# A change to a kernel

A Trainium2 kernel in Tile. Each change is traced through the code before it is run; then its result is given, and at the end why.

## The kernel

This version passes the check below. Parts that the changes do not touch are left out, as marked.

~~~python
import math
from contextlib import ExitStack
import concourse.bass as bass
import concourse.tile as tile
from concourse import mybir
from concourse._compat import with_exitstack
from concourse.bass import ds
from concourse.masks import make_identity
F32 = mybir.dt.float32
I32 = mybir.dt.int32
AF = mybir.ActivationFunctionType
ALU = mybir.AluOpType
AX = mybir.AxisListType
PSUM = bass.MemoryType.PSUM
DRAM = bass.MemoryType.DRAM
P = 128
CH = 56
JB = 7
S, V = 64, 32
F = S + 3 * V
EPS = 1e-5
NEG = -1.0e30
GR = 8
WN = 64
WC = 3
WM = 32
HW = 42
FAR = 1.0e6
R2, R3 = 1.0 / math.sqrt(2.0), 1.0 / math.sqrt(3.0)
def bc(ap, axis, n):
    ap = ap.unsqueeze(axis)
    shape = list(ap.shape)
    shape[axis] = n
    return ap.to_broadcast(shape)
@with_exitstack
def kernel_body(ctx: ExitStack, tc: tile.TileContext, t: dict, out: bass.AP):
    nc = tc.nc
    vec, act, pe, pool = nc.vector, nc.scalar, nc.tensor, nc.gpsimd
    NP = t["x"].shape[0]
    J = NP // P
    NB = J // JB
# ... lines 42 to 49 stand in the diff
    NBLK = -(-(NP + WN) // WN)
    NW0 = -(-NCH // WC)
    NBLK0 = NP // WM
    const = ctx.enter_context(tc.tile_pool(name="const", bufs=1))
    dram = ctx.enter_context(tc.tile_pool(name="dram", bufs=1, space=DRAM))
    ident = const.tile([P, P], F32, name="ident")
    make_identity(nc, ident)
    before = const.tile([P, P], F32, name="before")
# ... lines 58 to 63 left out
        base=0,
# ... lines 65 to 71 left out
    ones = const.tile([P, 1], F32, name="ones")
# ... lines 73 to 77 left out
    def load(pool_, src, rows, cols, name):
        w = pool_.tile([rows, cols], F32, name=name)
        nc.sync.dma_start(w, src)
        return w
# ... lines 82 to 86 left out
    def load_diag(pool_, src, name, scale=1.0):
# ... lines 88 to 95 left out
    def load_rows(pool_, src, n, name):
        w = pool_.tile([P, n], F32, name=name)
        nc.sync.dma_start(w, src.rearrange("(o n) -> o n", o=1).to_broadcast([P, n]))
        return w
# ... lines 100 to 112 stand in the diff
    }
    with tc.tile_pool(name="prep", bufs=1) as prep:
        n = NIT * CH
# ... lines 116 to 123 left out
        sh = prep.tile([P, n, 4], F32, name="sh")
# ... lines 125 to 152 left out
        with tc.tile_pool(name="prep_ps", bufs=2, space=PSUM) as ps, tc.tile_pool(name="prep_sb", bufs=3) as sb:
            for c in range(0, NCH, 32):
                m = min(32, NCH - c)
                pt = ps.tile([P, P], F32, name="pt")
                pe.transpose(pt[0 : 4 * m, :], y4[:, c : c + m, :].rearrange("p c i -> p (c i)"), ident)
# ... lines 158 to 167 stand in the diff
    win0G = const.tile([WM, NW0], I32, name="win0G")
    win0F = const.tile([P, NW0], F32, name="win0F")
    win0S = const.tile([P, NW0], I32, name="win0S")
    lane0 = const.tile([P, 1], F32, name="lane0")
    head = const.tile([P, 1], F32, name="head")
    with tc.tile_pool(name="win", bufs=1) as sb, tc.tile_pool(name="winp", bufs=1, space=PSUM) as ps:
# ... lines 174 to 184 left out
        one = sb.tile([1, P], F32, name="one")
        vec.memset(one, 1.0)
        first = sb.tile([1, NW], F32, name="first")
        vec.tensor_copy(first, d[0:1, :].rearrange("p (w c) -> p w c", c=GR // 2)[:, :, 0])
        pb = ps.tile([P, NW], F32, name="pb")
# ... lines 190 to 196 stand in the diff
            vec.tensor_scalar(winF[q, :], pair[q, :, h], lane[q, :], None, ALU.add)
        vec.tensor_copy(winX, winF)
        r = sb.tile([P, NCH], F32, name="r")
        vec.tensor_sub(
            r.rearrange("p (w c) -> p w c", c=GR // 2), d.rearrange("p (w c) -> p w c", c=GR // 2), bc(base, 2, GR // 2)
# ... lines 202 to 213 left out
        pe.matmul(pn, s, ones, start=True, stop=True)
# ... lines 215 to 217 left out
        b0 = sb.tile([1, NW0], F32, name="b0")
# ... lines 219 to 221 left out
        K = tab_n[0]
        vec.memset(hi[0][:, 0:K], -FAR)
        vec.tensor_copy(hi[0][:, K:], b0[:, 0 : NW0 - K])
        step, i = K, 0
# ... lines 226 to 243 left out
        nb = sb.tile([P, NW0], F32, name="nb")
# ... lines 245 to 248 left out
        far = sb.tile([P, NW0], F32, name="far")
        vec.tensor_scalar(far, bd, -FAR, None, ALU.mult)
        vec.tensor_add(win0F, nb, far)
        row = sb.tile([P, NW0], F32, name="row")
# ... lines 253 to 258 left out
        for q in range(WC):
# ... lines 260 to 267 left out
            vec.tensor_tensor(a[:, q:NCH:WC], bq, bd[:, 0:m], ALU.max)
        vec.tensor_scalar(r, d, float(NP - 1), None, ALU.is_lt)
        vec.tensor_mul(a, a, r)
# ... lines 271 to 276 stand in the diff
            pe.transpose(pt[0:m, :], d[:, c : c + m], ident)
            dt = sb.tile([P, P], F32, name="dt")
            vec.tensor_copy(dt[0:m, :], pt[0:m, :])
            nc.sync.dma_start(late0[c : c + m, :], dt[0:m, :])
        vec.tensor_reduce(s, a, AX.X, ALU.max)
        pe.matmul(pn, s, ones, start=True, stop=True)
# ... lines 283 to 300 left out
        pt = ps.tile([P, 4, P], F32, name="pt", bufs=3)
        pe.transpose(pt[0:S, 0, :], x[:, j, 0:S], ident)
        pe.transpose(pt[0 : 3 * V, 1, :], x[:, j, S:F], ident)
        xt = sb.tile([P, 2, P], F32, name="xt")
# ... lines 305 to 324 left out
        ft = sb.tile([P, 2, JB, F], F32, name="ft")
        for j in range(JB):
            xt = transposed(sb, ps, xn, j)
            po = ps.tile([P, 2, F], F32, name="po")
# ... lines 329 to 334 left out
    def pre(sb, ps, l, w, b, by_node):
# ... lines 336 to 338 left out
        ft = sb.tile([P, JB, F], F32, name="ft1")
        sk = sb.tile([P, JB, 192], F32, name="sk")
        for j in range(JB):
            xt = transposed(sb, ps, x, j)
            po = ps.tile([P, 512], F32, name="po")
# ... lines 344 to 351 left out
            else:
                act.copy(ft[:, j, :], po[:, 0:F])
                act.copy(sk[:, j, 0:sw], po[:, F : F + sw])
        s = slice(b * JB, (b + 1) * JB)
        nc.sync.dma_start(node_rows(feat[l + 1][0:NP, :])[:, s, :], ft)
# ... lines 357 to 395 stand in the diff
        tb = tables_of(sb, 0, b).rearrange("p k j (h w) -> p k (j h) w", h=4)
        mx = sb.tile([P, JB * 4], F32, name="mx")
        vec.tensor_reduce(mx, tb[:, :, :, 41].rearrange("p k m -> p m k"), AX.X, ALU.max)
        sc = sb.tile([P, K, JB * 4], F32, name="sc")
# ... lines 400 to 417 left out
            po = ps.tile([P, 512], F32, name="po")
# ... lines 419 to 424 left out
        o, _ = summed(sb, ps, l, w, b)
# ... lines 426 to 456 left out
    def products(sb, f, w, sh, y, tp, G, cross=True):
        fs, fv = f[:, :, 0:S], f[:, :, S:F].rearrange("p g (i c) -> p g i c", i=3)
        vb = tp[:, :, (96 if cross else 97) :].rearrange("p g (i c) -> p g i c", i=3)
        def ws(lo, n):
            return w[:, :, lo : lo + n]
        def wv(lo):
            return bc(w[:, :, lo : lo + V], 2, 3)
        if w is None:
            vec.tensor_mul(tp[:, :, 0:S], fs, y.to_broadcast([P, G, S]))
            vec.tensor_mul(vb[:, :, :, S : S + V], fv, bc(y.to_broadcast([P, G, V]), 2, 3))
            ts = fs
        else:
            u = f
            if y is not None:
                u = sb.tile([P, G, F], F32, name="u_y0", bufs=1)
                vec.tensor_mul(u, f, y.to_broadcast([P, G, F]))
            vec.tensor_mul(tp[:, :, 0:S], u[:, :, 0:S], ws(0, S))
            uv = u[:, :, S:F].rearrange("p g (i c) -> p g i c", i=3)
            vec.tensor_mul(vb[:, :, :, S : S + V], uv, wv(128))
            ts = sb.tile([P, G, S], F32, name="u_ts", bufs=1)
            vec.tensor_mul(ts, fs, ws(S, S))
        vec.tensor_mul(vb[:, :, :, 0:S], bc(ts, 2, 3), bc(sh[:, :, 0:3], 3, S))
        d = sb.tile([P, G, 3, V], F32, name="u_d", bufs=1)
        vec.tensor_mul(d, fv, bc(sh[:, :, 0:3], 3, V))
        vec.tensor_add(d[:, :, 0, :], d[:, :, 0, :], d[:, :, 1, :])
        if w is None:
            vec.tensor_add(tp[:, :, S:96], d[:, :, 0, :], d[:, :, 2, :])
        else:
            vec.tensor_add(d[:, :, 0, :], d[:, :, 0, :], d[:, :, 2, :])
            vec.tensor_mul(tp[:, :, S:96], d[:, :, 0, :], ws(160, V))
        if not cross:
            return
        if w is not None:
            q = sb.tile([P, G, 3, V], F32, name="u_q", bufs=1)
            vec.tensor_mul(q, fv, wv(192))
        else:
            q = fv
        e = sb.tile([P, G, 3, V], F32, name="u_e", bufs=1)
        vec.tensor_mul(d[:, :, 0:2, :], q[:, :, 1:3, :], bc(sh[:, :, 2:4], 3, V))
        vec.tensor_mul(d[:, :, 2, :], q[:, :, 0, :], bc(sh[:, :, 1], 2, V))
        vec.tensor_mul(e[:, :, 0, :], q[:, :, 2, :], bc(sh[:, :, 1], 2, V))
        vec.tensor_mul(e[:, :, 1:3, :], q[:, :, 0:2, :], bc(sh[:, :, 2:4], 3, V))
        vec.tensor_sub(vb[:, :, :, 96:128], d, e)
    def gather(o, table, idx):
        pool.indirect_dma_start(
            out=o,
            out_offset=None,
            in_=table,
            in_offset=bass.IndirectOffsetOnAxis(ap=idx, axis=0),
        )
# ... lines 507 to 509 left out
        same = sb.tile([P, GR, P], F32, name="same")
        vec.tensor_tensor(same, r, bc(idx, 2, P), ALU.is_equal)
        return same
    def scatter_rows(sb, same, idx_f, scat, g, G):
        m = sb.tile([P, G, P], F32, name="earlier", bufs=1)
        vec.tensor_mul(m, same, bc(before, 1, G))
        k = sb.tile([P, G], F32, name="n_earlier", bufs=1)
        vec.tensor_reduce(k, m, AX.X, ALU.add)
        vec.tensor_scalar(k, k, 0.0, None, ALU.is_equal)
        s = slice(g * G, (g + 1) * G)
        r = sb.tile([P, G], F32, name="row", bufs=1)
# ... lines 521 to 614 stand in the diff
        e = sb.tile([P, H * P], F32, name="e", bufs=3)
        for h in range(2):
            nc.sync.dma_start(e[h * S : (h + 1) * S, :], e_at(h))
        same = same_rows(sb, srow, src)
# ... lines 619 to 629 left out
            on = sb.tile([P, H, 2, WN], F32, name="on")
# ... lines 631 to 633 left out
            pt = ps.tile([P, 512], F32, name="ph", bufs=1)
# ... lines 635 to 637 left out
        ph = ps.tile([P, H * P], F32, name="ph", bufs=1)
        pe.matmul(ph, w["w1"], e, start=True, stop=True)
        hid = sb.tile([P, H * P], F32, name="hid")
# ... lines 641 to 654 left out
        for c in range(GR):
            pa = ps.tile([P, 480], F32, name="pa", bufs=2)
# ... lines 657 to 659 left out
            pool.indirect_dma_start(
                out=tabs[1][(g * GR + c) % K][:, :],
                out_offset=bass.IndirectOffsetOnAxis(ap=scat[:, c : c + 1], axis=0),
                in_=o,
# ... lines 664 to 711 stand in the diff
            ai = sb.tile([P, 1], I32, name="ai")
            vec.tensor_copy(ai, at)
            vec.tensor_scalar(at, at, float(WN), None, ALU.add)
# ... lines 715 to 726 stand in the diff
    def crossed(o, x, n, eng):
        b = x.rearrange("p c i (j k) -> p c (i j) k", k=V)
        for k, (p, q) in enumerate(((7, 5), (2, 6), (3, 1))):
            eng.tensor_tensor(o[:, 0:n, k, 96:P], b[:, 0:n, p, :], b[:, 0:n, q, :], ALU.subtract)
    class Window0:
        def __init__(self, w, sb, ps, n, yr, at, gi, y, rows, ids, node_idx, dst, tps):
            self.w, self.sb, self.ps, self.n = w, sb, ps, n
            self.yr, self.at = yr, at
            self.gi, self.y, self.ids, self.node_idx, self.dst = gi, y, ids, node_idx, dst
            self.rows, self.tps = rows, tps
        def load(self):
            sb, n = self.sb, self.n
            self.f = sb.tile([P, WC, F], F32, name="f", bufs=5)
            self.fw = sb.tile([WM, F], F32, name="fw", bufs=5)
            for c in range(n):
                yield gather(self.f[:, c, :], feat[0][:, :], self.gi[:, c : c + 1])
            gather(self.fw, feat[1][:, :], self.node_idx)
            self.dn = sb.tile([P, WC * P], self.dst.dtype, name="dn", bufs=3)
            nc.sync.dma_start(self.dn[:, 0 : n * P], self.dst.to_broadcast([P, n * P]))
        def masks(self):
            sb, e = self.sb, self.n * P
            self.on = sb.tile([P, WC * P], F32, name="on", bufs=3)
# ... lines 749 to 753 left out
            self.row = sb.tile([P, HW], F32, name="row", bufs=10)
# ... lines 755 to 758 left out
        def weights(self):
            n, w = self.n, self.w
            self.wy = self.ps.tile([P, 4, 512], F32, name="wy", bufs=1)
            half, c0 = self.at
            for c in range(n):
                for i in range(4):
                    q = slice(i * 32, (i + 1) * 32)
                    pe.matmul(
                        self.wy[:, i, c * F : (c + 1) * F],
                        self.yr[q, (c0 + c) * P : (c0 + c + 1) * P],
                        w["rbf"][q, half, :],
                        start=True,
                        stop=True,
                    )
# ... lines 773 to 780 left out
            x = self.sb.tile([P, WC, 3, 3 * V], F32, name="x1", bufs=2)
# ... lines 782 to 792 left out
            x = self.sb.tile([P, WC, 3, 3 * V], F32, name="x2", bufs=2)
# ... lines 794 to 808 left out
            self.xt[c] = self.sb.tile([P, 4, P], F32, name="xt", bufs=3)
# ... lines 810 to 832 left out
            self.sc = sb.tile([P, WC, 4], F32, name="sc", bufs=2)
# ... lines 834 to 865 left out
        def sums(self, c):
            if c == 0:
                self.pa = self.ps.tile([P, 481], F32, name="m", bufs=1)
            pe.matmul(self.pa, self.p[:, c * P : (c + 1) * P], self.m2[:, c, 0:481], start=c == 0, stop=c == self.n - 1)
            if c == self.n - 1:
                self.a = self.sb.tile([P, 481], F32, name="a", bufs=4)
                act.copy(self.a, self.pa)
# ... lines 873 to 902 left out
        def write(self, table):
            pool.indirect_dma_start(
                out=table[:, :],
                out_offset=bass.IndirectOffsetOnAxis(ap=self.rows, axis=0),
                in_=self.row,
                in_offset=None,
            )
# ... lines 910 to 925 left out
    def edge_loop0(w, res):
        with tc.tile_pool(name="sb0", bufs=1) as sb, tc.tile_pool(name="ps0", bufs=1, space=PSUM) as ps:
            def rotating(name, k, first):
                ts = [sb.tile([P, WC, 512], F32, name=f"{name}{i}") for i in range(k)]
                for x in ts:
                    vec.memset(x[:, :, 480:512], 0.0)
                    if first:
                        vec.memset(x[:, :, 480:481], first)
# ... lines 934 to 945 stand in the diff
                    return lambda *_: iter(())
            ws, yr = [], None
            with tc.manual_schedule():
                for s in range(NW0 + 10):
                    def at(lag):
# ... lines 951 to 1014 left out
            si = io.tile([P, CH], I32, name="si")
# ... lines 1016 to 1026 left out
            gi = sb.tile([WM, 1], I32, name="gi")
            vec.tensor_copy(gi, at_[0:WM, :])
            ri = sb.tile([P, 1], I32, name="ri")
# ... lines 1030 to 1077 left out
    def resident(wp):
        si = wp.tile([P, NIT, CH], I32, name="r_src")
        nc.sync.dma_start(si, t["src_col"].rearrange("(a p) c -> p a c", p=P))
        sf = wp.tile([P, NCH], F32, name="r_srcf")
        vec.tensor_copy(sf, si.rearrange("p a c -> p (a c)"))
        di = wp.tile([P, NIT, CH], I32, name="r_dst")
# ... lines 1084 to 1098 stand in the diff
        vec.tensor_copy(y5[:, :, 4:5], y5[:, :, 0:1])
        return {
            "src": si.rearrange("p a c -> p (a c)"),
            "srcf": sf,
            "rel": rel,
            "y": y5,
        }
# ... lines 1106 to 1113 stand in the diff
                "beta_s": load_rows(wp, t["L0_gnn_beta_s"], S, "beta_s"),
                "s": [load(wp, t["L0_gnn_Ws_src"], S, S, "ws_src"), load(wp, t["L0_gnn_Ws_dst"], S, S, "ws_dst")],
# ... lines 1116 to 1145 left out
            pt = ps.tile([P, 4, P], F32, name="pt", bufs=3)
# ... lines 1147 to 1149 left out
            po = ps.tile([P, 2, F], F32, name="po")
# ... lines 1151 to 1163 left out
            vec.tensor_scalar(cs[S:96, :], cs[S:96, :], R3, None, ALU.mult)
            vec.tensor_scalar(cv[96:P, :], cv[96:P, :], R2, None, ALU.mult)
            vec.tensor_scalar(ls, ls, cs, 0.5, ALU.mult, ALU.mult)
            vec.tensor_scalar(lv, lv, cv, 0.5, ALU.mult, ALU.mult)
# ... lines 1168 to 1174 stand in the diff
        w1, w2 = {1: ("W_fc1", "W_fc2"), 2: ("Wfc1", "Wfc2"), 3: ("fc_w1", "fc_w2")}[l]
        nin, wn = (16, 192) if l == 2 else (64, 224)
        a = wp.tile([2 * nin, P], F32, name="w1")
        vec.memset(a, 0.0)
        b = wp.tile([P, wn], F32, name="w2")
# ... lines 1180 to 1186 stand in the diff
        if l != 2:
            vec.tensor_scalar(b[:, 192:224], b[:, 192:224], R2, None, ALU.mult)
        return {"w1": a, "w2": b, "nin": nin, "hs": {1: 1.0, 2: 0.25, 3: 0.125}[l]}
    def out_weights(wp, l):
        n = f"L{l}_gnn_"
        if l == 1:
            os = load_scaled(wp, t[n + "W_out_s"], 96, 96, "os", 1.0 / 32.0)
            ov = load_scaled(wp, t[n + "W_out_v"], P, V, "ov", 1.0 / 32.0)
            return [(0, 96, os, 0, True, True)] + [(96 + i * P, P, ov, 96 + i * V, True, True) for i in range(3)]
# ... lines 1196 to 1199 left out
        rows = 448 if l == 2 else 640
# ... lines 1201 to 1203 left out
        def put(row, src, lo, scale=None):
# ... lines 1205 to 1217 left out
        def vectors(row, a, b, i, sign=1.0):
            put(row, wv[a:b, :], vat + i * V, None if sign == 1.0 else sign)
        scalars(0, 0, S)
# ... lines 1221 to 1237 stand in the diff
    def node_weights(wp, l):
        s8, s32 = 0.125, 1.0 / math.sqrt(32.0)
        fs, fv, ks, kv, a, b = {
# ... lines 1241 to 1250 left out
    for l in (1, 2, 3):
        with tc.tile_pool(name=f"w{l}", bufs=1) as wp:
            with tc.tile_pool(name=f"nodes{l}", bufs=2) as sb, tc.tile_pool(
                name=f"nodes{l}p", bufs=2, space=PSUM
            ) as ps:
# ... lines 1256 to 1267 left out
                for b in range(NB):
                    if l == 1:
                        post0(sb, ps, w0, b)
                    elif l == 2:
                        post_gated(sb, ps, 1, wo, b)
# ... lines 1273 to 1279 stand in the diff
        wo = out_weights(wp, 3)
        for b in range(NB):
            post_gated(sb, ps, 3, wo, b)
            s = slice(b * JB, (b + 1) * JB)
# ... lines 1284 to 1303 left out
    def padded(a, rows, value=0):
# ... lines 1305 to 1335 left out
    res = np.empty((n, F), got.dtype)
    res[:, order] = got[:n]
    return res
~~~

## The check

Each version is built for the chip and then run in the instruction-level simulator with its race detector on. The run must end, and the outputs must be finite and agree with the reference within bounds. A version can fail by a data race, a semaphore race, a deadlock, NaN or inf, wrong values, a read of memory that it has not written, or a refusal by the build. The simulator fills memory that was never written with NaN and refuses most reads of bytes that still belong to an earlier tile. Tile gives a tile its slot at its first write; tiles of one tag take their slots in the order in which the code first writes them, while other ready work may be reordered; a deadlock over slots is found when the kernel is built.

## Change 1, to the kernel above

~~~diff
--- before.py
+++ after.py
@@ -42,8 +42,7 @@
     E = t["src_row"].shape[1]
     NIT = E // (P * CH)
     TRASH = NP
-    ZR = -(-(NP + P) // (NIT * P))
-    NROWS = NIT * ZR * P
+    NROWS = NP + P
     NCH = NIT * CH
     NG = NCH // GR
     NW = 2 * NG
@@ -100,13 +99,14 @@
     late = dram.tile([NIT * P, CH], F32, name="late")
     sh_l1 = dram.tile([NIT * P, CH * 4], F32, name="sh_l1")
     late0 = dram.tile([NCH, P], F32, name="late0")
+    late0e = dram.tile([NIT * P, CH], F32, name="late0e")
     y_rows = dram.tile([NCH * 4, P], F32, name="y_rows")
     feat = [dram.tile([NROWS if i in (1, 2) else NP, F], F32, name=f"feat{i}") for i in range(5)]
     skip_w = {1: 192, 2: 160, 3: 192}
     skip = {l: dram.tile([NP, w], F32, name=f"skip{l}") for l, w in skip_w.items()}
     tab_n = {0: 2, 1: 3, 2: 2, 3: 2}
-    tab_w = {0: HW, 1: 480, 2: 449, 3: 640}
-    tab_r = {0: 4 * (NP + P), 1: NROWS, 2: NROWS, 3: NROWS}
+    tab_w = {0: HW, 1: 480, 2: 161, 3: 160}
+    tab_r = {0: 4 * (NP + P), 1: NROWS, 2: 4 * (NP + P), 3: 4 * (NP + P)}
     tabs = {
         l: [dram.tile([tab_r[l], tab_w[l]], F32, name=f"tab{l}_{k}") for k in range(tab_n[l])]
         for l in range(4)
@@ -158,10 +158,11 @@
                 yt = sb.tile([P, P], F32, name="yt")
                 act.copy(yt[0 : 4 * m, :], pt[0 : 4 * m, :])
                 nc.sync.dma_start(y_rows[4 * c : 4 * (c + m), :], yt[0 : 4 * m, :])
-    winS = const.tile([WN, NW], I32, name="winS")
     winX = const.tile([P, NG], I32, name="winX")
     winF = const.tile([P, NG], F32, name="winF")
     iota_n = const.tile([P, WN], F32, name="iota_n")
+    zeros = const.tile([P, 2560], F32, name="zeros")
+    vec.memset(zeros, 0.0)
     lane = const.tile([P, 1], F32, name="lane")
     todo = const.tile([1, 1], I32, name="todo")
     todo0 = const.tile([1, 1], I32, name="todo0")
@@ -190,7 +191,6 @@
         pe.matmul(pb, one, first, start=True, stop=True)
         base = sb.tile([P, NW], F32, name="base")
         vec.tensor_copy(base, pb)
-        vec.tensor_scalar(winS, base[0:WN, :], lane[0:WN, :], None, ALU.add)
         pair = base.rearrange("p (g h) -> p g h", h=2)
         for h in range(2):
             q = slice(h * WN, (h + 1) * WN)
@@ -271,6 +271,7 @@
         vec.tensor_scalar(d, d, FAR, None, ALU.add)
         vec.tensor_mul(d, d, a)
         vec.tensor_scalar(d, d, -FAR, None, ALU.add)
+        nc.sync.dma_start(late0e.rearrange("(a p) c -> p a c", p=P), d.rearrange("p (a c) -> p a c", a=NIT))
         for c in range(0, NCH, P):
             m = min(P, NCH - c)
             pt = ps.tile([P, P], F32, name="pt")
@@ -357,39 +358,48 @@
         nc.sync.dma_start(node_rows(skip[l])[:, s, :], sk[:, :, 0:sw])
     def tables_of(sb, l, b):
         k = tab_n[l]
-        w = tab_w[l] if l else 4 * HW
-        tb = sb.tile([P, k, JB, w], F32, name="tb", bufs=2 if l == 0 else 1)
+        h = 1 if l == 1 else 4
+        tb = sb.tile([P, k, JB, h * tab_w[l]], F32, name="tb", bufs=2 if l == 0 else 1)
         for i in range(k):
-            view = tabs[l][i][0 : NP if l else 4 * NP, :].rearrange("(p j) w -> p j w" if l else "(p j h) w -> p j (h w)", p=P, j=J)
+            view = tabs[l][i][0 : h * NP, :].rearrange("(p j h) w -> p j (h w)", p=P, j=J)
             eng = nc.sync if i % 2 else nc.scalar
             eng.dma_start(tb[:, i], view[:, b * JB : (b + 1) * JB, :])
         return tb
     def summed(sb, ps, l, w, b):
         tb = tables_of(sb, l, b)
-        for i in range(1, tab_n[l]):
-            vec.tensor_add(tb[:, 0], tb[:, 0], tb[:, i])
+        if l == 2:
+            x = sb.tile([P, JB, 449], F32, name="x2")
+            a, c = (tb[:, i].rearrange("p j (h w) -> p j h w", h=4) for i in range(2))
+            vec.tensor_add(x[:, :, 0:160], a[:, :, 0, 0:160], c[:, :, 0, 0:160])
+            vec.tensor_add(x[:, :, 448], a[:, :, 0, 160], c[:, :, 0, 160])
+            q = x[:, :, 160:448].rearrange("p j (h w) -> p j h w", h=3)
+            vec.tensor_add(q, a[:, :, 1:4, 0:96], c[:, :, 1:4, 0:96])
+        else:
+            for i in range(1, tab_n[l]):
+                vec.tensor_add(tb[:, 0], tb[:, 0], tb[:, i])
+            x = tb[:, 0]
         o = sb.tile([P, JB, 192], F32, name="sums")
         for j in range(JB):
             po = ps.tile([P, 512], F32, name="po")
-            xs, n = [], 0
+            xs_, n = [], 0
             for k in range(0, len(w), 4):
                 part = w[k : k + 4]
                 pt = ps.tile([P, 4, P], F32, name="pt", bufs=3)
                 for q, (lo, m, *_) in enumerate(part):
-                    pe.transpose(pt[0:m, q, :], tb[:, 0, j, lo : lo + m], ident)
+                    pe.transpose(pt[0:m, q, :], x[:, j, lo : lo + m], ident)
                 xt = sb.tile([P, 4, P], F32, name=f"st{k}")
                 if all(m == P for _, m, *_ in part):
                     act.copy(xt[:, 0 : len(part), :], pt[:, 0 : len(part), :])
                 else:
                     for q, (lo, m, *_) in enumerate(part):
                         act.copy(xt[0:m, q, :], pt[0:m, q, :])
-                xs += [xt[0:m, q, :] for q, (lo, m, *_) in enumerate(part)]
-            for x, (lo, m, m_w, at, first, last) in zip(xs, w):
+                xs_ += [xt[0:m, q, :] for q, (lo, m, *_) in enumerate(part)]
+            for xt, (lo, m, m_w, at, first, last) in zip(xs_, w):
                 c = m_w.shape[-1]
-                pe.matmul(po[:, at : at + c], x, m_w, start=first, stop=last)
+                pe.matmul(po[:, at : at + c], xt, m_w, start=first, stop=last)
                 n = max(n, at + c)
             vec.tensor_copy(o[:, j, 0:n], po[:, 0:n])
-        return o, tb[:, 0, :, tab_w[l] - 1]
+        return o, x[:, :, 448] if l == 2 else None
     def post0(sb, ps, w, b):
         x = X[:, b * JB : (b + 1) * JB, :]
         K = tab_n[0]
@@ -521,94 +531,199 @@
         vec.tensor_scalar(r, idx_f[:, s], trash, None, ALU.subtract)
         vec.tensor_mul(r, r, k)
         vec.tensor_scalar(scat[:, s], r, trash, None, ALU.add)
-    def blocks(l):
-        if l == 3:
-            return 13 * V, [
-                [(8, 1, 5, 0)],
-                [(1, 1, 3, 160), (6, 1, 2, 256)],
-                [(0, 1, 3, 320), (5, 2, 2, 416)],
-                [(1, 1, 2, 480), (4, 1, 3, 544)],
-            ]
-        return 10 * V, [[(5, 1, 5, 0)], [(1, 1, 3, 160)], [(0, 1, 3, 256)], [(1, 1, 2, 352), (4, 1, 1, 416)]]
-    def group23(l, w, sb, ps, g, gi, rel, y, e_at, sc):
-        K = tab_n[l]
-        wn = 192 if l == 2 else 224
-        nin = w["nin"]
-        H = GR // 2
-        f = sb.tile([P, GR, F], F32, name="f", bufs=3)
-        for c in range(GR):
-            gather(f[:, c, :], feat[l + 1][:, :], gi[:, c : c + 1])
-        e = sb.tile([2 * nin, H * P], F32, name="e", bufs=3)
-        for h in range(2):
-            nc.sync.dma_start(e[h * nin : (h + 1) * nin, :], e_at(h))
-        on = sb.tile([P, GR, WN], F32, name="on")
-        vec.tensor_tensor(on, bc(rel, 2, WN), bc(iota_n, 1, GR), ALU.is_equal)
-        oy = sb.tile([P, GR, 4, WN], F32, name="oy")
-        vec.tensor_mul(oy, bc(on, 2, 4), bc(y, 3, WN))
-        ph = ps.tile([P, H * P], F32, name="ph", bufs=1)
-        pe.matmul(ph, w["w1"], e, start=True, stop=True)
-        hid = sb.tile([P, H * P], F32, name="hid")
-        act.activation(hid, ph, AF.Silu, scale=w["hs"])
-        ww = sb.tile([P, GR, wn], F32, name="ww")
-        for c in range(0, H, 2):
-            pw = [ps.tile([P, 2, wn], F32, name="pw", bufs=3) for h in range(2)]
-            for k in range(2):
-                for h in range(2):
-                    q = slice(h * S, (h + 1) * S)
-                    pe.matmul(pw[h][:, k, :], hid[q, (c + k) * P : (c + k + 1) * P], w["w2"][q, :], start=True, stop=True)
-            for h in range(2):
-                act.copy(ww[:, h * H + c : h * H + c + 2, :], pw[h])
-        n, parts = blocks(l)
-        pr = sb.tile([P, GR, n], F32, name="pr")
-        fs, fv = f[:, :, 0:S], f[:, :, S:F].rearrange("p g (i c) -> p g i c", i=3)
-        pb = pr.rearrange("p g (b c) -> p g b c", c=V)
-        lo = 8 if l == 3 else 5
-        vec.tensor_mul(pr[:, :, lo * V : lo * V + S], fs, ww[:, :, 0:S])
-        vec.tensor_mul(pr[:, :, V : V + S], fs, ww[:, :, S : 2 * S])
-        vec.tensor_mul(pb[:, :, lo + 2 : lo + 5, :], fv, bc(ww[:, :, 128:160], 2, 3))
-        vec.tensor_mul(pb[:, :, 3:5, :], fv[:, :, 0:3:2, :], bc(ww[:, :, 160:192], 2, 2))
-        vec.tensor_mul(pb[:, :, 0, :], fv[:, :, 1, :], ww[:, :, 160:192])
-        if l == 3:
-            vec.tensor_mul(pb[:, :, 5:8, :], fv, bc(ww[:, :, 192:224], 2, 3))
-        nb = 1 if l == 2 else 2
-        pa = ps.tile([P, nb, 512], F32, name="pa", bufs=2)
-        for c in range(H):
-            for i in range(4):
-                for q, (b0, step, m, at) in enumerate(parts[i]):
-                    bank, col = (at // 320, at % 320) if l == 3 else (0, at)
-                    first = c == 0 and q == 0 and (i == 0 or (l == 3 and i == 2))
-                    for h in range(2):
-                        pe.matmul(
-                            pa[h * WN : (h + 1) * WN, bank, col : col + m * V],
-                            oy[:, h * H + c, i, :],
-                            pb[:, h * H + c, b0 : b0 + (m - 1) * step + 1 : step, :],
-                            start=first,
-                            stop=c == H - 1,
-                            skip_group_check=True,
-                        )
+    class Pair23:
+        BLOCKS = {
+            2: (10, [[(5, 1, 5)], [(0, 1, 3)], [(1, 1, 3)], [(1, 1, 2), (4, 1, 1)]]),
+            3: (13, [[(8, 1, 5)], [(2, 1, 5)], [(0, 1, 5)], [(1, 1, 3), (5, 2, 2)]]),
+        }
+        def __init__(self, l, w, sb, ps, ns, gi, rel, y, e_at, rows, prs):
+            self.l, self.w, self.sb, self.ps, self.ns = l, w, sb, ps, ns
+            self.gi, self.rel, self.y, self.e_at, self.rows, self.prs = gi, rel, y, e_at, rows, prs
+            self.n = sum(ns)
+            self.halves = [h for h in range(2) if ns[h]]
+        def load(self):
+            sb, nin = self.sb, self.w["nin"]
+            self.f = sb.tile([P, 2 * WC, F], F32, name="f", bufs=4)
+            self.e = sb.tile([2 * nin, WC * P], F32, name="e", bufs=4)
+            for h in self.halves:
+                nc.sync.dma_start(self.e[h * nin : (h + 1) * nin, 0 : self.ns[h] * P], self.e_at(h))
+            for c in range(self.n):
+                yield gather(self.f[:, c, :], feat[self.l + 1][:, :], self.gi[:, c : c + 1])
+        def hidden(self):
+            w, m = self.w, self.ns[0] * P
+            ph = self.ps.tile([P, 512], F32, name="pp", bufs=2)
+            k = len(self.halves) * w["nin"]
+            pe.matmul(ph[:, 0:m], w["w1"][0:k, :], self.e[0:k, 0:m], start=True, stop=True)
+            self.hid = self.sb.tile([P, WC * P], F32, name="hid", bufs=2)
+            act.activation(self.hid[:, 0:m], ph[:, 0:m], AF.Silu, scale=w["hs"])
+        def weights(self):
+            w = self.w["w2"]
+            wn = w.shape[-1]
+            self.ww = self.ps.tile([P, 2 * WC, 256], F32, name="ww", bufs=2)
+            for c in range(self.ns[0]):
+                for h in self.halves:
+                    if c < self.ns[h]:
+                        q = slice(h * S, (h + 1) * S)
+                        o = self.ww[:, h * WC + c, 0:wn]
+                        pe.matmul(o, self.hid[q, c * P : (c + 1) * P], w[q, :], start=True, stop=True)
+            if self.l == 2:
+                self.wy = self.sb.tile([P, 2 * WC, 96], F32, name="wy", bufs=2)
+                for c in range(self.n):
+                    act.activation(self.wy[:, c, :], self.ww[:, c, 0:96], AF.Copy, scale=self.y[:, c, 0:1])
+        def places(self):
+            n = self.n
+            self.oy = oy = self.sb.tile([P, 2 * WC, P], F32, name="oy", bufs=3)
+            oy4 = oy.rearrange("p c (i m) -> p c i m", i=4)[:, 0:n]
+            eq = (bc(self.rel, 2, WM), bc(iota_n[:, 0:WM], 1, n), ALU.is_equal)
+            if self.l == 2:
+                vec.tensor_tensor(oy4[:, :, 0, :], *eq)
+                vec.tensor_mul(oy4[:, :, 1:4, :], bc(oy4[:, :, 0, :], 2, 3), bc(self.y[:, :, 1:4], 3, WM))
+            else:
+                on = self.sb.tile([P, 2 * WC, WM], F32, name="on", bufs=2)
+                vec.tensor_tensor(on[:, 0:n], *eq)
+                vec.tensor_mul(oy4, bc(on[:, 0:n], 2, 4), bc(self.y, 3, WM))
+        def products(self):
+            l, n = self.l, self.n
+            self.pr = next(self.prs)
+            pr = self.pr[:, 0:n]
+            f, ww = self.f[:, 0:n], self.ww[:, 0:n]
+            fs, fv = f[:, :, 0:S], f[:, :, S:F].rearrange("p g (i c) -> p g i c", i=3)
+            lo = 8 if l == 3 else 5
+            pb = pr[:, :, 0 : (lo + 5) * V].rearrange("p g (b c) -> p g b c", c=V)
+            wy = ww if l == 3 else self.wy[:, 0:n]
+            def pairs(b0, b1, y, w):
+                vec.tensor_mul(pb[:, :, b0 : b1 + 1 : b1 - b0, :], fv[:, :, 0:3:2, :], bc(w, 2, 2))
+                vec.tensor_mul(pb[:, :, y, :], fv[:, :, 1, :], w)
+            vec.tensor_mul(pr[:, :, lo * V : (lo + 2) * V], fs, wy[:, :, 0:S])
+            vec.tensor_mul(pb[:, :, lo + 2 : lo + 5, :], fv, bc(wy[:, :, S:96], 2, 3))
+            if l == 3:
+                vec.tensor_mul(pr[:, :, 2 * V : 4 * V], fs, ww[:, :, 96:160])
+                pairs(6, 7, 0, ww[:, :, 160:192])
+                pairs(1, 4, 5, ww[:, :, 192:224])
+            else:
+                vec.tensor_mul(pr[:, :, V : 3 * V], fs, ww[:, :, 96:160])
+                pairs(0, 4, 3, ww[:, :, 160:192])
+        def sums(self, h):
+            nb, parts = self.BLOCKS[self.l]
+            m = nb * V + (self.l == 2)
+            pa = self.ps.tile([P, 512], F32, name="pp", bufs=2)
+            for c in range(self.ns[h]):
+                q = h * WC + c
+                pe.matmul(pa[:, 0:m], self.oy[:, q, :], self.pr[:, q, 0:m], start=c == 0, stop=c == self.ns[h] - 1)
+            if h == 0:
+                self.o = [None] * 2
+            o = self.o[h] = self.sb.tile([P, tab_w[self.l]], F32, name="o", bufs=8)
+            for i, ps_ in enumerate(parts):
+                q, at = slice(i * WM, (i + 1) * WM), 0
+                for b0, step, k in ps_:
+                    e = k * V + (self.l == 2 and i == 0)
+                    if step == 1:
+                        act.copy(o[q, at : at + e], pa[q, b0 * V : b0 * V + e])
+                    else:
+                        x = pa[q, 0 : nb * V].rearrange("p (b c) -> p b c", c=V)
+                        act.copy(o[q, at : at + e].rearrange("p (b c) -> p b c", c=V), x[:, b0 : b0 + (k - 1) * step + 1 : step, :])
+                    at += k * V
+        def write(self, h, op=ALU.bypass):
+            pool.indirect_dma_start(
+                out=tabs[self.l][h][:, :],
+                out_offset=bass.IndirectOffsetOnAxis(ap=self.rows[h], axis=0),
+                in_=self.o[h],
+                in_offset=None,
+                compute_op=op,
+            )
+    def edge_loop23(l, w, res):
+        ft = {2: "es16T", 3: "ef64T"}[l]
+        def rotating(sb, k):
+            nb = Pair23.BLOCKS[l][0]
+            ts = [sb.tile([P, 2 * WC, nb * V + (l == 2)], F32, name=f"pr{i}") for i in range(k)]
             if l == 2:
-                for h in range(2):
-                    pe.matmul(
-                        pa[h * WN : (h + 1) * WN, 0, 448:449],
-                        on[:, h * H + c, :],
-                        ones,
-                        start=False,
-                        stop=c == H - 1,
-                        skip_group_check=True,
-                    )
-        o = sb.tile([P, tab_w[l]], F32, name="o")
-        if l == 3:
-            act.copy(o.rearrange("p (a b) -> p a b", a=2), pa[:, :, 0:320])
-        else:
-            act.copy(o, pa[:, 0, 0:449])
-        for h in range(2):
-            pool.indirect_dma_start(
-                out=tabs[l][h % K][:, :],
-                out_offset=bass.IndirectOffsetOnAxis(ap=sc[h], axis=0),
-                in_=o[h * WN : (h + 1) * WN, :],
-                in_offset=None,
-                compute_op=ALU.add,
-            )
+                for x in ts:
+                    vec.memset(x[:, :, nb * V : nb * V + 1], 1.0)
+            while True:
+                yield from ts
+        with tc.tile_pool(name=f"sb{l}", bufs=1) as sb, tc.tile_pool(name=f"ps{l}", bufs=1, space=PSUM) as ps:
+            prs = rotating(sb, 3)
+            if l == 2:
+                for i in range(8):
+                    o = sb.tile([P, tab_w[l]], F32, name="o", bufs=8)
+                    vec.memset(o, 0.0)
+            xs = []
+            NPAIR = -(-NW0 // 2)
+            with tc.manual_schedule():
+                for s in range(NPAIR + 4):
+                    if s < NPAIR:
+                        c0 = s * 2 * WC
+                        ns = [max(0, min(WC, NCH - c0 - h * WC)) for h in range(2)]
+                        q = slice(c0, c0 + sum(ns))
+                        def e_at(h, c0=c0, ns=ns):
+                            c = c0 + h * WC
+                            return t[ft][:, c * P : (c + ns[h]) * P]
+                        rows = [win0S[:, 2 * s + h : 2 * s + h + 1] for h in range(2) if ns[h]]
+                        xs.append(Pair23(l, w, sb, ps, ns, res["src"][:, q], res["rel"][:, q], res["y"][:, q, 0:4], e_at, rows, prs))
+                    x0, x1, x2, x3, x4 = (xs[s - k] if 0 <= s - k < NPAIR else None for k in range(5))
+                    load = x0.load() if x0 else iter(())
+                    if x4:
+                        x4.write(0)
+                    for _ in range(3):
+                        next(load, None)
+                    if x2:
+                        x2.places()
+                    if x3:
+                        x3.sums(0)
+                    if x1:
+                        x1.hidden()
+                    if x2:
+                        x2.weights()
+                        x2.products()
+                    if x4 and 1 in x4.halves:
+                        x4.write(1)
+                    for _ in load:
+                        pass
+                    if x3 and 1 in x3.halves:
+                        x3.sums(1)
+        with ExitStack() as c2:
+            n = nc.values_load(todo0[0:1, 0:1], min_val=0, max_val=NIT)
+            it = c2.enter_context(tc.For_i(0, n, 1))
+            io = c2.enter_context(tc.tile_pool(name=f"late{l}", bufs=1))
+            rows = ds(it * P, P)
+            far = io.tile([P, CH], F32, name="far")
+            nc.sync.dma_start(far, late0e[rows, :])
+            si = io.tile([P, CH], I32, name="si")
+            nc.sync.dma_start(si, t["src_col"][rows, :])
+            y = io.tile([P, CH, 4], F32, name="y")
+            nc.sync.dma_start(y, t["ea5"][rows, :].rearrange("p (c i) -> p c i", i=5)[:, :, 0:4])
+            at = io.tile([P, 1], F32, name="at")
+            vec.tensor_copy(at, lane0)
+            c2.enter_context(tc.For_i(0, NBLK0, 1))
+            sb = c2.enter_context(tc.tile_pool(name=f"lsb{l}", bufs=1))
+            ps = c2.enter_context(tc.tile_pool(name=f"lps{l}", bufs=1, space=PSUM))
+            prs = rotating(sb, 1)
+            if l == 2:
+                for i in range(8):
+                    o = sb.tile([P, tab_w[l]], F32, name="o", bufs=8)
+                    vec.memset(o, 0.0)
+            rel = sb.tile([P, CH], F32, name="rel")
+            vec.tensor_scalar(rel, far, at[:, 0:1], None, ALU.subtract)
+            vec.tensor_scalar(rel, rel, lane0, None, ALU.add)
+            ri = sb.tile([P, 1], I32, name="ri")
+            vec.tensor_scalar(ri, at, 4.0, head, ALU.mult, ALU.add)
+            vec.tensor_scalar(at, at, float(WM), None, ALU.add)
+            for c0 in range(0, CH, 2 * WC):
+                ns = [max(0, min(WC, CH - c0 - h * WC)) for h in range(2)]
+                q = slice(c0, c0 + sum(ns))
+                def e_at(h, c0=c0, ns=ns):
+                    return t[ft][:, ds(it * (CH * P) + (c0 + h * WC) * P, ns[h] * P)]
+                x = Pair23(l, w, sb, ps, ns, si[:, q], rel[:, q], y[:, q, :], e_at, [ri, ri], prs)
+                for _ in x.load():
+                    pass
+                x.hidden()
+                x.weights()
+                x.places()
+                x.products()
+                for h in x.halves:
+                    x.sums(h)
+                for h in x.halves:
+                    x.write(h, ALU.add)
     def group1(w, sb, ps, g, dst, rel, sh, e_at, src, srow, sc):
         H = GR // 2
         K = tab_n[1]
@@ -664,48 +779,38 @@
                 in_offset=None,
                 compute_op=ALU.add,
             )
-    def edge_loop(l, w, res):
-        ft = {1: "ef64T", 2: "es16T", 3: "ef64T"}[l]
-        nin = w["nin"]
+    def edge_loop1(w, res):
         H = GR // 2
-        with tc.tile_pool(name=f"sb{l}", bufs=2) as sb, tc.tile_pool(name=f"ps{l}", bufs=2, space=PSUM) as ps:
-            if l == 1:
-                sh = sb.tile([P, NIT, CH * 4], F32, name="r_sh", bufs=1)
-                nc.sync.dma_start(sh, sh_l1.rearrange("(a p) m -> p a m", p=P))
-                sh = sh.rearrange("p a (c i) -> p (a c) i", i=4)
+        with tc.tile_pool(name="sb1", bufs=2) as sb, tc.tile_pool(name="ps1", bufs=2, space=PSUM) as ps:
+            sh = sb.tile([P, NIT, CH * 4], F32, name="r_sh", bufs=1)
+            nc.sync.dma_start(sh, sh_l1.rearrange("(a p) m -> p a m", p=P))
+            sh = sh.rearrange("p a (c i) -> p (a c) i", i=4)
             for g in range(NG):
                 s = slice(g * GR, (g + 1) * GR)
                 def e_at(h, g=g):
-                    return t[ft][:, (g * GR + h * H) * P : (g * GR + (h + 1) * H) * P]
-                if l == 1:
-                    def dst_at(h, g=g):
-                        return t["dst_row"][0:1, (g * GR + h * H) * P : (g * GR + (h + 1) * H) * P]
-                    srow = t["src_row"][0:1, g * GR * P : (g + 1) * GR * P]
-                    group1(w, sb, ps, g, dst_at, None, sh[:, s, :], e_at, res["srcf"][:, s], srow, (winX[:, g : g + 1], winF[:, g : g + 1]))
-                else:
-                    sc = [winS[:, 2 * g + h : 2 * g + h + 1] for h in range(2)]
-                    group23(l, w, sb, ps, g, res["src"][:, s], res["rel"][:, s], res["y"][:, s, 0:4], e_at, sc)
+                    return t["ef64T"][:, (g * GR + h * H) * P : (g * GR + (h + 1) * H) * P]
+                def dst_at(h, g=g):
+                    return t["dst_row"][0:1, (g * GR + h * H) * P : (g * GR + (h + 1) * H) * P]
+                srow = t["src_row"][0:1, g * GR * P : (g + 1) * GR * P]
+                group1(w, sb, ps, g, dst_at, None, sh[:, s, :], e_at, res["srcf"][:, s], srow, (winX[:, g : g + 1], winF[:, g : g + 1]))
         with ExitStack() as c2:
             n = nc.values_load(todo[0:1, 0:1], min_val=0, max_val=NIT)
             it = c2.enter_context(tc.For_i(0, n, 1))
-            io = c2.enter_context(tc.tile_pool(name=f"late{l}", bufs=1))
+            io = c2.enter_context(tc.tile_pool(name="late1", bufs=1))
             rows = ds(it * P, P)
             far = io.tile([P, CH], F32, name="far")
             nc.sync.dma_start(far, late[rows, :])
             si = io.tile([P, CH], I32, name="si")
             nc.sync.dma_start(si, t["src_col"][rows, :])
             y = io.tile([P, CH, 4], F32, name="y")
-            if l == 1:
-                sf = io.tile([P, CH], F32, name="sf")
-                vec.tensor_copy(sf, si)
-                nc.sync.dma_start(y, sh_l1[rows, :].rearrange("p (c i) -> p c i", i=4))
-            else:
-                nc.sync.dma_start(y, t["ea5"][rows, :].rearrange("p (c i) -> p c i", i=5)[:, :, 0:4])
+            sf = io.tile([P, CH], F32, name="sf")
+            vec.tensor_copy(sf, si)
+            nc.sync.dma_start(y, sh_l1[rows, :].rearrange("p (c i) -> p c i", i=4))
             at = io.tile([P, 1], F32, name="at")
             vec.tensor_copy(at, lane)
             c2.enter_context(tc.For_i(0, NBLK, 1))
-            sb = c2.enter_context(tc.tile_pool(name=f"lsb{l}", bufs=1))
-            ps = c2.enter_context(tc.tile_pool(name=f"lps{l}", bufs=2, space=PSUM))
+            sb = c2.enter_context(tc.tile_pool(name="lsb1", bufs=1))
+            ps = c2.enter_context(tc.tile_pool(name="lps1", bufs=2, space=PSUM))
             rel = sb.tile([P, CH], F32, name="rel")
             vec.tensor_scalar(rel, far, at[:, 0:1], None, ALU.subtract)
             vec.tensor_scalar(rel, rel, lane, None, ALU.add)
@@ -715,12 +820,9 @@
             for g in range(CH // GR):
                 s = slice(g * GR, (g + 1) * GR)
                 def e_at(h, g=g):
-                    return t[ft][:, ds(it * (CH * P) + (g * GR + h * H) * P, H * P)]
-                if l == 1:
-                    srow = t["src_row"][0:1, ds(it * (CH * P) + g * GR * P, GR * P)]
-                    group1(w, sb, ps, g, None, rel[:, s], y[:, s, :], e_at, sf[:, s], srow, (ai,))
-                else:
-                    group23(l, w, sb, ps, g, si[:, s], rel[:, s], y[:, s, :], e_at, [ai[0:WN, :]] * 2)
+                    return t["ef64T"][:, ds(it * (CH * P) + (g * GR + h * H) * P, H * P)]
+                srow = t["src_row"][0:1, ds(it * (CH * P) + g * GR * P, GR * P)]
+                group1(w, sb, ps, g, None, rel[:, s], y[:, s, :], e_at, sf[:, s], srow, (ai,))
     def dotted(o, x, n):
         b = x.rearrange("p c i (j k) -> p c (i j) k", k=V)
         vec.tensor_reduce(o[:, 0:n, 3, S:96], b[:, 0:n, 0:9:4, :].rearrange("p c b k -> p c k b"), AX.X, ALU.add)
@@ -934,12 +1036,16 @@
                 while True:
                     yield from ts
             tps = (rotating("tp", 2, 0.0), rotating("m2", 3, 1.0))
-            fills = [(l, k, r) for r in range(0, NROWS // P, ZR) for l in range(1, 4) for k in range(tab_n[l])]
+            ZC = zeros.shape[-1]
+            fills = [
+                (l, k, c) for l in range(1, 4) for k in range(tab_n[l]) for c in range(0, tab_r[l] // P * tab_w[l], ZC)
+            ]
             def fill():
                 if fills:
-                    l, k, r = fills.pop(0)
-                    view = tabs[l][k].rearrange("(p r) w -> p r w", p=P)
-                    nc.sync.dma_start(view[:, r : r + ZR, :], w["zeros"][:, :, 0 : tab_w[l]])
+                    l, k, c = fills.pop(0)
+                    view = tabs[l][k].rearrange("(p r) w -> p (r w)", p=P)
+                    m = min(ZC, view.shape[1] - c)
+                    nc.sync.dma_start(view[:, c : c + m], zeros[:, 0:m])
             class none:
                 n = 0
                 def __getattr__(self, name):
@@ -1084,15 +1190,16 @@
         nc.sync.dma_start(di, t["dst_col"].rearrange("(a p) c -> p a c", p=P))
         rel = wp.tile([P, NCH], F32, name="r_rel")
         vec.tensor_copy(rel, di.rearrange("p a c -> p (a c)"))
-        r = rel.rearrange("p (g h c) -> p g h c", h=2, c=GR // 2)
-        fi = wp.tile([1, NW], F32, name="r_first")
-        vec.tensor_copy(fi, rel[0:1, :].rearrange("p (w c) -> p w c", c=GR // 2)[:, :, 0])
+        fi = wp.tile([1, NW0], F32, name="r_first")
+        vec.tensor_copy(fi, rel[0:1, 0:NCH:WC])
         one = wp.tile([1, P], F32, name="r_one")
         vec.memset(one, 1.0)
         with tc.tile_pool(name="r_ps", bufs=1, space=PSUM) as ps:
-            pb = ps.tile([P, NW], F32, name="r_pb")
+            pb = ps.tile([P, NW0], F32, name="r_pb")
             pe.matmul(pb, one, fi, start=True, stop=True)
-            vec.tensor_sub(r, r, bc(pb.rearrange("p (g h) -> p g h", h=2), 3, GR // 2))
+            for q in range(WC):
+                r = rel[:, q:NCH:WC]
+                vec.tensor_sub(r, r, pb[:, 0 : r.shape[-1]])
         y = wp.tile([P, NIT, CH * 5], F32, name="r_y")
         nc.sync.dma_start(y, t["ea5"].rearrange("(a p) m -> p a m", p=P))
         y5 = y.rearrange("p a (c i) -> p (a c) i", i=5)
@@ -1106,8 +1213,6 @@
     res = resident(ctx.enter_context(tc.tile_pool(name="resident", bufs=1)))
     with ExitStack() as c0:
         wp = c0.enter_context(tc.tile_pool(name="w0", bufs=1))
-        zeros = wp.tile([P, ZR, 640], F32, name="zeros")
-        vec.memset(zeros, 0.0)
         with tc.tile_pool(name="nodes0", bufs=2) as sb, tc.tile_pool(name="nodes0p", bufs=2, space=PSUM) as ps:
             w = {
                 "gamma_s": load_rows(wp, t["L0_gnn_gamma_s"], S, "gamma_s"),
@@ -1168,7 +1273,6 @@
             adot = wp.tile([P, S], F32, name="adot")
             nc.sync.dma_start(adot, t["L0_gnn_alpha_dot"].rearrange("o h a -> o (h a)").to_broadcast([P, S]))
             we = {"rbf": rbf, "ms": ms, "mv": load(wp, t["L0_gnn_Wv_val"], P, V, "w_mv"), "ls": ls, "lv": lv, "adot": adot}
-        we["zeros"] = zeros
         edge_loop0(we, res)
     def edge_weights(wp, l):
         n = f"L{l}_gnn_"
@@ -1180,7 +1284,11 @@
         for h in range(2):
             q = slice(h * S, (h + 1) * S)
             nc.sync.dma_start(a[h * nin : (h + 1) * nin, q], t[n + w1])
-            nc.sync.dma_start(b[q, :], t[n + w2])
+            if l == 1:
+                nc.sync.dma_start(b[q, :], t[n + w2])
+            else:
+                for to, lo, m in ((0, 0, S), (S, 128, V), (96, S, S), (160, 160, wn - 160)):
+                    nc.sync.dma_start(b[q, to : to + m], t[n + w2][:, lo : lo + m])
         if l != 1:
             vec.tensor_scalar(b, b, 0.125, None, ALU.mult)
         vec.tensor_scalar(b[:, 160:192], b[:, 160:192], R3, None, ALU.mult)
@@ -1221,17 +1329,18 @@
         for i in range(3):
             vectors(S + i * V, S, 96, i)
         if l == 2:
-            for i, (s_, d_) in enumerate(((160, 224), (288, 256), (352, 416))):
+            for i, (s_, d_) in enumerate(((192, 160), (256, 320), (352, 416))):
                 vectors(s_, 0, S, i)
                 scalars(d_, S, 96)
             vec.tensor_scalar(big, big, r, None, ALU.mult)
         else:
-            for i, (s_, d_, c_) in enumerate(((160, 224, 256), (352, 320, 416), (480, 544, 576))):
+            for i, (s_, d_, c_) in enumerate(
+                ((160, 288, {1: 256, 2: 224}), (384, 320, {0: 352, 2: 448}), (512, 608, {0: 480, 1: 576}))
+            ):
                 vectors(s_, 0, S, i)
                 scalars(d_, S, 96)
-                for j in sorted({0, 1, 2} - {i}):
-                    vectors(c_, 96, P, 3 - i - j, -1.0 if (j - i) % 3 == 1 else 1.0)
-                    c_ += V
+                for j, at in c_.items():
+                    vectors(at, 96, P, 3 - i - j, -1.0 if (j - i) % 3 == 1 else 1.0)
             vec.tensor_scalar(big[:, :, 0:96], big[:, :, 0:96], 0.25 / math.sqrt(96.0), None, ALU.mult)
             vec.tensor_scalar(big[:, :, 96:192], big[:, :, 96:192], 0.25 / math.sqrt(128.0), None, ALU.mult)
         return [(k * P, min(P, rows - k * P), big[0 : min(P, rows - k * P), k, :], 0, k == 0, k == nk - 1) for k in range(nk)]
@@ -1273,7 +1382,7 @@
                     else:
                         post2(sb, ps, wo, b)
                     pre(sb, ps, l, w, b, l != 1)
-            edge_loop(l, we, res)
+            edge_loop1(we, res) if l == 1 else edge_loop23(l, we, res)
     with tc.tile_pool(name="w4", bufs=1) as wp, tc.tile_pool(name="nodes4", bufs=2) as sb, tc.tile_pool(
         name="nodes4p", bufs=2, space=PSUM
     ) as ps:
~~~

### Trace

1. Hunks in order.
- `ZR` goes; `NROWS = NP + P`.
- New DRAM tile `late0e`; tables 2 and 3 become four rows per node, widths 161 and 160.
- `winS` goes; `zeros` [P, 2560] moves into `const`.
- The `winS` write goes.
- `d` is stored into `late0e`.
- `tables_of` and `summed` use the four-row layout; new SBUF tile `x2` [P, 7, 449].
- `group23` is replaced by `Pair23` and `edge_loop23`: PSUM tags `pp` (2 bufs) and `ww` (2 bufs), SBUF tags `f`, `e`, `hid`, `wy`, `oy`, `on`, `pr*`, `o` (8 bufs), and a late loop.
- `edge_loop` becomes `edge_loop1`.
- `fills` go in flat pieces of 2560 columns.
- `rel` is taken relative to windows of `WC` chunks, PSUM `r_pb` [P, NW0].
- Old `zeros` and `we["zeros"]` go.
- `w2` columns are permuted for layers 2 and 3.
- Row offsets in `out_weights` change.
- The call site picks the loop.

2. PSUM budget in `edge_loop23`. `ww` is 6 × 256 × 4 = 6144 bytes, 3 banks, 6 for two bufs. `pp` is 2048 bytes, 2 banks for two bufs. The total is 8 of 8 banks, and the late pool `lps` opens after the first has closed. It fits exactly.

3. Banks inside `ww`. Each slot `self.ww[:, h * WC + c, 0:wn]` starts at a multiple of 1024 bytes: slots 0 and 1 are the tile's bank 0, slots 2 and 3 bank 1, slots 4 and 5 bank 2. The operands are `self.hid[q, ...]` and `w[q, :]` with `q = slice(h * S, (h + 1) * S)`, so h = 0 uses array rows 0 to 63 and h = 1 rows 64 to 127. For ns = [3, 3] the issue order is:
- c0 h0: slot 0, bank 0, rows 0
- c0 h1: slot 3, bank 1, rows 64
- c1 h0: slot 1, bank 0, rows 0
- c1 h1: slot 4, bank 2, rows 64
- c2 h0: slot 2, bank 1, rows 0
- c2 h1: slot 5, bank 2, rows 64

All six write 128 partitions. Bank 1 is written by both row tiles, on all four quadrants.

4. Does anything order slot 3 against slot 2? Both are TensorE matmuls into one tile, so Tile gives them queue order only. The later matmul needs `hid` and `w2`, which the first matmul already waited for, so no semaphore falls between them. The Trainium skill, "PSUM — Partial Sum Buffer", states that different row tiles may not access one bank at the same time, that software must synchronise them, and that such writes raise the collision error. The Trainium skill, "TensorE: Matmul & The Clock Gate", states that matmuls start and end in program order but that those on different row groups run concurrently; this does not put the start of slot 2 after the end of slot 3. The two matmuls issued in between carry no wait. The removed code gave each `h` its own `pw` tile, and that separation went with it. This is an unordered pair of writes to one bank, first at s = 2, where `x2 = xs[0]`, in layer 2.

5. `start=True` on shared banks of `ww`. Each matmul is a whole group. A later start clears bits and leaves data, so slots 0, 3 and 4 keep their values. In `sums`, `pa` has one group per tile, with `start=c == 0`; no second group opens in that bank.

6. Who writes `o` for l = 2? `tab_w[2]` is 161. Part 0, (5, 1, 5), has e = 161 and writes `o[0:32, 0:161]` from `pa[.., 160:321]`, inside m = 321. Parts 1 and 2 write columns 0:96. Part 3 writes 0:64 and then 64:96. Columns 96:161 of partitions 32 to 127 are not written under this tile. `write` passes `in_=self.o[h]`, the whole tile. The eight `vec.memset(o, 0.0)` lines write eight earlier tiles of tag `o`; the tile made in `sums` is a new one, so those bytes still belong to an earlier tile. The simulator refuses that read. The first `x4.write(0)` comes at s = 4, and it depends on `sums` at s = 3, which depends on `products` and so on all six matmuls of step 3. For l = 3 every part covers five blocks, 160 columns, which fills the tile.

7. Last pair, `hidden`. It reads `self.e[0:k, 0:m]` with m = ns[0] × P, while half 1 loads only ns[1] × P columns. NCH = 56 × NIT leaves 0, 2 or 4 modulo 6, giving ns = [3, 3], [2, 0] or [3, 1]. With [2, 0], `halves` is [0] and k = nin covers loaded rows only. With [3, 1], rows nin:2·nin of columns 128:384 are stale. NIT is not printed; such a read would come near the end of the loop. In the late loop c0 = 54 gives [2, 0], the safe case.

8. Slot lifetimes. `f` is loaded at s and read by `products` at s + 2: 3 live of 4. `e` is read at s + 1. `hid` is written at s + 1 and read at s + 2, with the next one written first: 2 of 2. `oy` lives from s + 2 to s + 3: at most 2 of 3 at the point of a new write. `pp` runs `sums(0)`, `hidden`, `sums(1)`, each drained by ScalarE instructions issued directly after it. `o` holds at most 4 of 8. No slot cycle appears.

9. Operand legality. `products` reads `ww` from PSUM as the only PSUM input of each `tensor_mul`. The `act.copy` calls keep the same quadrant `q` on both sides. ScalarE (`wy`) and VectorE both read `ww` banks; Tile serialises two engines within one tile. `pr` blocks 0 to 9 (l = 2) and 0 to 12 (l = 3) are all written, and column 320 is set by the memset on the same persistent `pr` tiles.

10. New names. `late0e` is written in the window setup before any late loop reads it. `zeros` is set in `const` before `fill`. For the flat fill, `tab_r[l] // P * tab_w[l]` equals `view.shape[1]`, and `m` clips the last piece. Whether every fill is issued before the loop ends is decided in lines that are left out. In `resident`, `r = rel[:, q:NCH:WC]` has at most NW0 columns, matching `pb`.

11. `summed` and weights, l = 2. `x2` columns: 0:160 from row 0; 160:256 from blocks 0, 1, 2; 256:352 from blocks 1, 2, 3; 352:448 from blocks 1, 2, 4. Scalars are blocks 1 and 2, so they sit at 192, 256, 352 and the dot terms at 160, 320, 416, equal to `((192, 160), (256, 320), (352, 416))`. The `w2` permutation leaves columns 160 and up in place for the `R3` and `R2` scales. `tb` grows from 25144 to 36064 bytes and `x2` adds 2 × 12572; the SBUF total cannot be formed from the printed lines.

12. Ranking. Layers 0 and 1 show no new fault. In layer 2 the bank 1 pair of step 4 has no ordering on any schedule and is met at s = 2. The stale read of step 6 is also certain, but it lies downstream of those matmuls, at s = 4. Step 7 is only possible and later. The forecast is a failure by the PSUM bank conflict in `Pair23.weights`, with the stale read of `o` next if that pair is let through.

Verdict before the run: it fails with a data race (chance of passing: 5 in 100).

### Result

The version failed with a data race.

~~~text
PsumBankConflict: PSUM bank conflict (core 0): PE WRITE(ww_63790) and the earlier PE WRITE(ww_63790) both use PSUM bank 3, partitions 0-31, and nothing orders them: the earlier instruction is PE instruction #18604 and engine PE is only synchronized with PE instructions through #18601. PSUM collision: two Tensor Engine matmuls from different row tiles (stationary operands at SBUF partitions 64 and 0, tiling mode 64x128) write the same PSUM bank quadrant (partitions 0-127 and 0-127) without ordering. The PE array runs different row tiles of one tiling mode concurrently; on trn2 this is NRT error 1004 (PSUM_COLLISION) at 4 or more fp32 columns per matmul and silently wrong sums at 1-2 columns.
Prior Instruction I-63792 :  PE Matmult out=[dt.float32@ww_63790_set+768:[[1536, 128], [1, 192]]] in=[dt.float32@w2_62024_set+12288:[[192, 64], [1, 192]], dt.float32@hid_63759_set+24576:[[384, 64], [1, 128]]] start_tensor_calc=True stop_tensor_calc=True tile_size=(64, 128) tile_position=(64, 0) 
Current Instruction I-63795 :  PE Matmult out=[dt.float32@ww_63790_set+512:[[1536, 128], [1, 192]]] in=[dt.float32@w2_62024_set:[[192, 64], [1, 192]], dt.float32@hid_63759_set+256:[[384, 64], [1, 128]]] start_tensor_calc=True stop_tensor_calc=True tile_size=(64, 128) tile_position=(0, 0) 
~~~

## Trying a fix

Steps 3 and 4 found this: I-63792 writes `ww` at +768 (slot 3) from row 64, I-63795 at +512 (slot 2) from row 0, in PSUM bank 3. Full-height stationaries with zero-padded `w2` remove the row tiles; steps 6 and 7 are mended too.

~~~diff
--- before.py
+++ after.py
@@ -548,4 +548,7 @@
             for h in self.halves:
                 nc.sync.dma_start(self.e[h * nin : (h + 1) * nin, 0 : self.ns[h] * P], self.e_at(h))
+            if 0 < self.ns[1] < self.ns[0]:
+                lo, hi = self.ns[1] * P, self.ns[0] * P
+                nc.sync.dma_start(self.e[nin : 2 * nin, lo:hi], zeros[nin : 2 * nin, 0 : hi - lo])
             for c in range(self.n):
                 yield gather(self.f[:, c, :], feat[self.l + 1][:, :], self.gi[:, c : c + 1])
@@ -564,7 +567,6 @@
                 for h in self.halves:
                     if c < self.ns[h]:
-                        q = slice(h * S, (h + 1) * S)
                         o = self.ww[:, h * WC + c, 0:wn]
-                        pe.matmul(o, self.hid[q, c * P : (c + 1) * P], w[q, :], start=True, stop=True)
+                        pe.matmul(o, self.hid[:, c * P : (c + 1) * P], w[:, h, :], start=True, stop=True)
             if self.l == 2:
                 self.wy = self.sb.tile([P, 2 * WC, 96], F32, name="wy", bufs=2)
@@ -614,4 +616,6 @@
                 self.o = [None] * 2
             o = self.o[h] = self.sb.tile([P, tab_w[self.l]], F32, name="o", bufs=8)
+            if self.l == 2:
+                vec.memset(o[:, 96:161], 0.0)
             for i, ps_ in enumerate(parts):
                 q, at = slice(i * WM, (i + 1) * WM), 0
@@ -644,8 +648,4 @@
         with tc.tile_pool(name=f"sb{l}", bufs=1) as sb, tc.tile_pool(name=f"ps{l}", bufs=1, space=PSUM) as ps:
             prs = rotating(sb, 3)
-            if l == 2:
-                for i in range(8):
-                    o = sb.tile([P, tab_w[l]], F32, name="o", bufs=8)
-                    vec.memset(o, 0.0)
             xs = []
             NPAIR = -(-NW0 // 2)
@@ -699,8 +699,4 @@
             ps = c2.enter_context(tc.tile_pool(name=f"lps{l}", bufs=1, space=PSUM))
             prs = rotating(sb, 1)
-            if l == 2:
-                for i in range(8):
-                    o = sb.tile([P, tab_w[l]], F32, name="o", bufs=8)
-                    vec.memset(o, 0.0)
             rel = sb.tile([P, CH], F32, name="rel")
             vec.tensor_scalar(rel, far, at[:, 0:1], None, ALU.subtract)
@@ -1281,19 +1277,20 @@
         a = wp.tile([2 * nin, P], F32, name="w1")
         vec.memset(a, 0.0)
-        b = wp.tile([P, wn], F32, name="w2")
+        b = wp.tile([P, 1 if l == 1 else 2, wn], F32, name="w2")
+        vec.memset(b, 0.0)
         for h in range(2):
             q = slice(h * S, (h + 1) * S)
             nc.sync.dma_start(a[h * nin : (h + 1) * nin, q], t[n + w1])
             if l == 1:
-                nc.sync.dma_start(b[q, :], t[n + w2])
+                nc.sync.dma_start(b[q, 0, :], t[n + w2])
             else:
                 for to, lo, m in ((0, 0, S), (S, 128, V), (96, S, S), (160, 160, wn - 160)):
-                    nc.sync.dma_start(b[q, to : to + m], t[n + w2][:, lo : lo + m])
+                    nc.sync.dma_start(b[q, h, to : to + m], t[n + w2][:, lo : lo + m])
         if l != 1:
             vec.tensor_scalar(b, b, 0.125, None, ALU.mult)
-        vec.tensor_scalar(b[:, 160:192], b[:, 160:192], R3, None, ALU.mult)
+        vec.tensor_scalar(b[:, :, 160:192], b[:, :, 160:192], R3, None, ALU.mult)
         if l != 2:
-            vec.tensor_scalar(b[:, 192:224], b[:, 192:224], R2, None, ALU.mult)
-        return {"w1": a, "w2": b, "nin": nin, "hs": {1: 1.0, 2: 0.25, 3: 0.125}[l]}
+            vec.tensor_scalar(b[:, :, 192:224], b[:, :, 192:224], R2, None, ALU.mult)
+        return {"w1": a, "w2": b[:, 0, :] if l == 1 else b, "nin": nin, "hs": {1: 1.0, 2: 0.25, 3: 0.125}[l]}
     def out_weights(wp, l):
         n = f"L{l}_gnn_"
~~~

All `ww` matmuls now span 128 rows, so no row tiles remain; the zero half of `w2` cancels the other half of `hid`, which is finite once a short half of `e` is zero-filled. The fresh `memset` covers columns 96:161 of each `o`. PSUM stays at 8 banks; SBUF grows by at most 896 bytes per partition. The main risk is a fault further on in layer 2 or 3, never reached so far. Chance of passing: 74 in 100.

The patched version passed the check.

It was not run on a chip. The patch cures the fault: no row tiles are left in `ww`. It gives up the overlap of the two 64-row halves. Separate banks per half would need four banks a tile, and two bufs would leave none for `pp`. The `memset` of `o` and the zero-fill of `e` were not tested alone, so neither is proven.

## Why change 1 failed

The deciding rule comes from the message and from the Trainium skill, "PSUM — Partial Sum Buffer": different row tiles may not access one bank at once, and software must synchronise them. In the passing kernel each `h` had its own `pw` tile. With 192 columns each, an overlap on a chip raises the collision error; not run.

The second fault, the stale read of `o`, was not met by a run. Its rule: a fill of an earlier tile of a tag does not count for the next one, so each new `o` must have every byte that `write` reads written under it.

The trace in hindsight. Steps 3 and 4 decided it, and 192 columns confirm layer 2. The failing run got past the build, which settles the SBUF total left open in step 11 and the PSUM budget of step 2. Step 7 rested on the unprinted `NIT`, step 10 on left-out lines for `fill`. The patched version ran to the end with right values, which bears out the layouts of step 11 and the fills of step 10. It changed the lines of steps 6 and 7 as well, so neither of those faults was seen in a run.

To carry over. When matmuls of one tiling mode run on different row tiles, as the start partitions of their SBUF operands decide (here 0 and 64), map every output to its 2 KiB bank and 32-partition quadrants, and check that no quadrant of a bank is written by two row tiles without a wait or an explicit drain between them. Slots of one PSUM tile can share a bank.
